# A change to a kernel

A Trainium2 kernel in Tile for eight cores. Each change is traced through the code before it is run; then its result is given, and at the end why.

## The inputs

From the reference program:

~~~python
kernel_name = 'mk_seq_preln_d1_jaxref_r4_cf9b87'
~~~

The reference program's inputs, by name, type and shape, before any split over the cores:

~~~text
L0_attn_input_tensor: bfloat16 [4, 1024, 256]
L0_attn_ln_gamma: bfloat16 [256]
L0_attn_ln_beta: bfloat16 [256]
L0_attn_W_in: bfloat16 [256, 1160]
L0_attn_b_in: bfloat16 [1160]
L0_attn_A_log: bfloat16 [8]
L0_attn_D_skip: bfloat16 [8]
L0_attn_dt_bias: bfloat16 [8]
L0_attn_W_out: bfloat16 [512, 256]
L0_attn_b_out: bfloat16 [256]
L0_ffn_Wr: bfloat16 [8, 256]
L0_ffn_br: bfloat16 [8]
L0_ffn_Wl1: bfloat16 [8, 256, 1024]
L0_ffn_bl1: bfloat16 [8, 1024]
L0_ffn_Wl2: bfloat16 [8, 512, 256]
L0_ffn_bl2: bfloat16 [8, 256]
L0_ffn_biases_N: bfloat16 [8]
~~~

## The kernel

This version passes the check below.

~~~python
import concourse.bass as bass
from concourse import mybir
from concourse.libnrt import PhysicalAddress
from concourse.replica_groups import get_dma_mask_from_physical, logical_to_physical_core_id
F32 = mybir.dt.float32
BF = mybir.dt.bfloat16
ACT = mybir.ActivationFunctionType
OP = mybir.AluOpType
EPS = 1e-5
CAP = 64
NT = 4
ORDERED = {mybir.EngineType.PE, mybir.EngineType.Activation, mybir.EngineType.DVE, mybir.EngineType.Pool}
def input_shard_spec():
    return {"L0_attn_input_tensor": (("core_a", "core_b"), "hbm", None)}
def kernel(tc, ins, outs):
    nc = tc.nc
    V, S, G, PE = nc.vector, nc.scalar, nc.gpsimd, nc.tensor
    out = outs[0]
    x = ins["L0_attn_input_tensor"]
    W_in, W_out = ins["L0_attn_W_in"], ins["L0_attn_W_out"]
    Wl1, Wl2 = ins["L0_ffn_Wl1"], ins["L0_ffn_Wl2"]
    with (
        tc.sbuf_pool(name="const", bufs=1) as cp,
        tc.sbuf_pool(name="work", bufs=2) as wp,
        tc.psum_pool(name="ps", bufs=1) as pp,
    ):
        def ps_t():
            return pp.tile([128, 1024], BF, tag="pt", name="pt", bufs=2)
        def ps_m(shape=(128, 512)):
            return pp.tile(list(shape), F32, tag="mm", name="mm", bufs=6)
        x_sb = cp.tile([128, NT, 256], BF, name="x_sb")
        xv = x[:, :, :].rearrange("b (c p) d -> p (b c) d", p=128)
        nc.sync.dma_start(out=x_sb[:, 0:2, :], in_=xv[:, 0:2, :])
        nc.scalar.dma_start(out=x_sb[:, 2:4, :], in_=xv[:, 2:4, :])
        w_in = cp.tile([128, 2, 1160], BF, name="w_in")
        w_inv = W_in[:, :].rearrange("(k p) n -> p k n", p=128)
        nc.scalar.dma_start(out=w_in[:, :, 512:1160], in_=w_inv[:, :, 512:1160])
        vec = cp.tile([4, 128], BF, name="vec")
        nc.sync.dma_start(out=vec[0:2, :], in_=ins["L0_attn_ln_gamma"][:].rearrange("(k p) -> k p", p=128))
        nc.sync.dma_start(out=vec[2:4, :], in_=ins["L0_attn_ln_beta"][:].rearrange("(k p) -> k p", p=128))
        srow = cp.tile([1, 32], BF, name="srow")
        nc.sync.dma_start(out=srow[:, 0:8], in_=ins["L0_attn_A_log"][:].unsqueeze(0))
        nc.sync.dma_start(out=srow[:, 8:16], in_=ins["L0_attn_D_skip"][:].unsqueeze(0))
        hp = cp.tile([128, 256], BF, name="hp")
        V.memset(hp[:], 0.0)
        PT = cp.tile([128, 2, 2, 8, 128], BF, name="PT")
        G.memset(PT[64:128, :, 0].rearrange("p h e t -> p h (e t)"), 0.0)
        ones = cp.tile([128, 512], BF, name="ones")
        V.memset(ones[:], 1.0)
        o128 = ones[:, 0:128]
        mhalf = cp.tile([128, 4], F32, name="mhalf")
        V.memset(mhalf[:], -0.5)
        one1 = cp.tile([128, 1], F32, name="one1")
        V.memset(one1[:], 0.0)
        brow = cp.tile([128, 1160], BF, name="brow")
        V.memset(brow[:], 0.0)
        nc.sync.dma_start(out=brow[0:1, :], in_=ins["L0_attn_b_in"][:].unsqueeze(0))
        nc.sync.dma_start(out=brow[1:2, 1152:1160], in_=ins["L0_attn_dt_bias"][:].unsqueeze(0))
        w_cc = cp.tile([128, 2, 128], BF, name="w_cc")
        b_cc = cp.tile([128, 128], BF, name="b_cc")
        V.memset(b_cc[:], 0.0)
        for g in range(2):
            nc.sync.dma_start(out=w_cc[:, :, g * 64 : (g + 1) * 64], in_=w_inv[:, :, 1088:1152])
            nc.sync.dma_start(out=b_cc[0:1, g * 64 : (g + 1) * 64], in_=ins["L0_attn_b_in"][1088:1152].unsqueeze(0))
        nc.sync.dma_start(out=w_in[:, :, 0:512], in_=w_inv[:, :, 0:512])
        w_out = cp.tile([128, 4, 256], BF, name="w_out")
        nc.sync.dma_start(out=w_out[:], in_=W_out[:, :].rearrange("(k p) n -> p k n", p=128))
        bl2 = cp.tile([8, 256], BF, name="bl2")
        nc.sync.dma_start(out=bl2[:], in_=ins["L0_ffn_bl2"][:, :])
        wl1 = cp.tile([128, 8, 2, 1024], BF, name="wl1")
        wl2 = cp.tile([128, 8, 4, 256], BF, name="wl2")
        def load_experts(q, part):
            if part & 1:
                nc.sync.dma_start(
                    out=wl1[:, 2 * q : 2 * q + 2, :, :],
                    in_=Wl1[2 * q : 2 * q + 2, :, :].rearrange("e (k p) n -> p e k n", p=128),
                )
            if part & 2:
                nc.sync.dma_start(
                    out=wl2[:, 2 * q : 2 * q + 2, :, :],
                    in_=Wl2[2 * q : 2 * q + 2, :, :].rearrange("e (k p) n -> p e k n", p=128),
                )
        vec2 = cp.tile([64, 128], BF, name="vec2")
        wr = cp.tile([8, 256], BF, name="wr")
        bo = cp.tile([128, 272], BF, name="bo")
        V.memset(bo[:], 0.0)
        nc.sync.dma_start(out=bo[0:1, 0:256], in_=ins["L0_attn_b_out"][:].unsqueeze(0))
        nc.sync.dma_start(out=bo[0:1, 256:264], in_=ins["L0_ffn_br"][:].unsqueeze(0))
        nc.sync.dma_start(out=bo[0:1, 264:272], in_=ins["L0_ffn_br"][:].unsqueeze(0))
        nc.sync.dma_start(out=bo[1:2, 264:272], in_=ins["L0_ffn_biases_N"][:].unsqueeze(0))
        nc.sync.dma_start(out=wr[:], in_=ins["L0_ffn_Wr"][:, :])
        nc.sync.dma_start(out=vec2[:, :], in_=ins["L0_ffn_bl1"][:, :].rearrange("e (m p) -> (e m) p", p=128))
        load_experts(0, 1)
        ident = cp.tile([128, 128], BF, name="ident")
        triU = cp.tile([128, 128], BF, name="triU")
        triS = cp.tile([128, 128], BF, name="triS")
        m1 = cp.tile([128, 128], BF, name="m1")
        triX = cp.tile([128, 128, 8], BF, name="triX")
        iotaX = cp.tile([128, 64, 8], BF, name="iotaX")
        st = cp.tile([128, NT, 6], F32, name="st")
        mv = cp.tile([128, NT, 2], F32, name="mv")
        rv = cp.tile([128, NT], F32, name="rv")
        u = cp.tile([128, NT, 256], BF, name="u")
        nT = cp.tile([128, 2, 512], BF, name="nT")
        vcol = cp.tile([128, 4], F32, name="vcol")
        bc = cp.tile([128, 16], F32, name="bc")
        eA = cp.tile([128, 8], F32, name="eA")
        D_bc = cp.tile([128, 8], BF, name="D_bc")
        dmy = cp.tile([128, 1], F32, name="dmy")
        dt = cp.tile([128, NT, 8], F32, name="dt")
        a = cp.tile([128, NT, 8], BF, name="a")
        ecs = cp.tile([128, 152], F32, name="ecs")
        dtw = cp.tile([128, 2, NT, 8], F32, name="dtw")
        xwF = cp.tile([128, NT, 8, 64], BF, name="xwF")
        DI = cp.tile([128, 8, 128], BF, name="DI")
        xs = cp.tile([128, NT, 8, 64], BF, name="xs")
        xw = cp.tile([128, 3, 8, 64], BF, name="xw")
        dtx = cp.tile([128, NT, 8, 64], BF, name="dtx")
        Bt = cp.tile([128, NT, 64], BF, name="Bt")
        BT = cp.tile([64, 512], BF, name="BT")
        CT = cp.tile([128, 512], BF, name="CT")
        dec = cp.tile([128, NT, 4], F32, name="dec")
        pdec = cp.tile([128, NT, 4], F32, name="pdec")
        H = cp.tile([128, 3, 256], F32, name="H")
        hb = cp.tile([128, NT, 256], BF, name="hb")
        Fb = cp.tile([128, 256], BF, name="Fb")
        aU = cp.tile([128, NT, 128, 8], BF, name="aU")
        M = cp.tile([128, NT, 8, 128], BF, name="M")
        sz = cp.tile([128, NT, 512], BF, name="sz")
        r1 = cp.tile([128, NT], F32, name="r1")
        nm1 = cp.tile([128, NT], F32, name="nm1")
        base = cp.tile([128, NT, 256], F32, name="base")
        vcol2 = cp.tile([128, 64], F32, name="vcol2")
        wrT = cp.tile([128, 2, 16], BF, name="wrT")
        x1 = cp.tile([128, NT, 256], F32, name="x1")
        n2 = cp.tile([128, NT, 256], BF, name="n2")
        ga = [[cp.tile([128, 4, 512], BF, name=f"ga{hf}{j}") for j in range(2)] for hf in range(2)]
        def x2_of(c):
            return ga[c // 2][0][:, 0, c % 2 * 256 : c % 2 * 256 + 256]
        s2 = cp.tile([128, NT, 6], F32, name="s2")
        m2 = cp.tile([128, NT, 2], F32, name="m2")
        def spin(n, w=512):
            pw = ps_m()
            for _ in range(n):
                PE.matmul(pw[:, 0:w], lhsT=o128, rhs=ones[:, 0:w], start=True, stop=True)
        def spin_in(t, n):
            for _ in range(n):
                PE.matmul(t[:, 0:512], lhsT=o128, rhs=ones[:], start=True, stop=True)
        def tok(k, c):
            return nT[:, k, c * 128 : (c + 1) * 128]
        def proj(dst, c, lo, hi):
            PE.matmul(dst, lhsT=tok(0, c), rhs=w_in[:, 0, lo:hi], start=True, stop=False)
            PE.matmul(dst, lhsT=tok(1, c), rhs=w_in[:, 1, lo:hi], start=False, stop=False)
            PE.matmul(dst, lhsT=o128, rhs=brow[:, lo:hi], start=False, stop=True)
        def rows(t):
            return t.rearrange("p h d -> p (h d)")
        def route(logical, target):
            src, dst = logical_to_physical_core_id(logical), logical_to_physical_core_id(target)
            return PhysicalAddress.from_phys(dst), get_dma_mask_from_physical(src, dst)
        shared = [hp[:], *(g[:] for pair in ga for g in pair)]
        with (
            tc.manual_schedule(engines=ORDERED),
            tc.collective(replica_groups=[list(range(8))], shared_outs=shared, sems=5) as cc,
        ):
            G.affine_select(out=ident[:], in_=o128, compare_op=OP.is_equal, fill=0.0, base=0,
                            pattern=[[-1, 128]], channel_multiplier=1)
            G.affine_select(out=triU[:], in_=o128, compare_op=OP.is_ge, fill=0.0, base=0,
                            pattern=[[1, 128]], channel_multiplier=-1)
            G.affine_select(out=m1[:], in_=o128, compare_op=OP.is_gt, fill=0.0, base=0,
                            pattern=[[-1, 128]], channel_multiplier=1)
            S.activation(out=dmy[:], in_=one1[:], func=ACT.Exp)
            for c in range(NT):
                V.bn_stats(out=st[:, c, :], in_=x_sb[:, c, :])
                if c % 2:
                    V.bn_aggr(out=mv[:, c - 1, :], in_=st[:, c - 1, :])
                    V.bn_aggr(out=mv[:, c, :], in_=st[:, c, :])
                    hs = slice(c - 1, c + 1)
                    V.tensor_scalar(out=rv[:, hs], in0=mv[:, hs, 1], scalar1=1.0 + EPS, scalar2=EPS * EPS,
                                    op0=OP.mult, op1=OP.add)
                    G.tensor_tensor(out=rv[:, hs], in0=rv[:, hs], in1=mhalf[:, 0:2], op=OP.pow)
            spin(6)
            pb = ps_m()
            PE.matmul(pb[:, 0:16], lhsT=ones[0:1, 0:128], rhs=srow[:, 0:16], start=True, stop=True)
            pt = ps_t()
            PE.transpose(pt[:, 0:4], vec[:, :], ident[0:4, 0:4])
            V.tensor_copy(out=vcol[:], in_=pt[:, 0:4])
            V.tensor_copy(out=bc[:], in_=pb[:, 0:16])
            V.tensor_copy(out=D_bc[:], in_=pb[:, 8:16])
            V.tensor_scalar(out=r1[:], in0=mv[:, :, 1], scalar1=EPS, scalar2=None, op0=OP.add)
            S.activation(out=eA[:], in_=bc[:, 0:8], func=ACT.Exp)
            S.activation(out=dmy[:], in_=eA[:, 0:1], func=ACT.Softplus)
            G.tensor_copy(out=triX[:], in_=triU[:].unsqueeze(2).to_broadcast([128, 128, 8]))
            G.tensor_tensor(out=DI[:], in0=ident[:].unsqueeze(1).to_broadcast([128, 8, 128]),
                            in1=D_bc[:].unsqueeze(2).to_broadcast([128, 8, 128]), op=OP.mult)
            G.affine_select(out=triS[:], in_=o128, compare_op=OP.is_gt, fill=0.0, base=0,
                            pattern=[[1, 128]], channel_multiplier=-1)
            G.tensor_tensor(out=r1[:], in0=r1[:], in1=mhalf[:], op=OP.pow)
            G.iota(iotaX[:], pattern=[[1, 64], [0, 8]], base=-256, channel_multiplier=0,
                   allow_small_or_imprecise_dtypes=True)
            for hf in range(2):
                pt = ps_t()
                ptv = pt[:].rearrange("p (k t) -> p k t", k=2)
                for c in (2 * hf, 2 * hf + 1):
                    V.tensor_scalar(out=u[:, c, :], in0=x_sb[:, c, :], scalar1=mv[:, c, 0:1],
                                    scalar2=rv[:, c : c + 1], op0=OP.subtract, op1=OP.mult)
                for c in range(2):
                    for k in range(2):
                        PE.transpose(ptv[:, k, c * 128 : (c + 1) * 128],
                                     u[:, 2 * hf + c, k * 128 : (k + 1) * 128], ident[:])
                V.tensor_scalar(out=nT[:, 0, hf * 256 : (hf + 1) * 256], in0=ptv[:, 0, 0:256],
                                scalar1=vcol[:, 0:1], scalar2=vcol[:, 2:3], op0=OP.mult, op1=OP.add)
                S.activation(out=nT[:, 1, hf * 256 : (hf + 1) * 256], in_=ptv[:, 1, 0:256], func=ACT.Identity,
                             scale=vcol[:, 1:2], bias=vcol[:, 3:4])
                if hf == 0:
                    spin(3)
            px = {}
            def x_proj(c):
                px[c] = ps_m()
                proj(px[c][:], c, 512, 1024)
            pdt = ps_m()
            for c in (0, 1):
                proj(pdt[:, c * 8 : c * 8 + 8], c, 1152, 1160)
            x_proj(0)
            for c in (2, 3):
                proj(pdt[:, c * 8 : c * 8 + 8], c, 1152, 1160)
            S.activation(out=dt[:].rearrange("p c h -> p (c h)"), in_=pdt[:, 0:32], func=ACT.Softplus)
            V.scalar_tensor_tensor(out=a[:], in0=dt[:], scalar=-1.0, in1=eA[:].unsqueeze(1).to_broadcast([128, NT, 8]),
                                   op0=OP.mult, op1=OP.mult)
            x_proj(1)
            pBt = ps_m()
            for c in range(2):
                proj(pBt[:, c * 64 : (c + 1) * 64], c, 1024, 1088)
            pcs = ps_m()
            av = a[:].rearrange("p c h -> p (c h)")
            PE.matmul(pcs[:, 96:128], lhsT=m1[:], rhs=av, start=True, stop=False)
            for d in (1, 2, 3):
                PE.matmul(pcs[:, 96 : 128 - 8 * d], lhsT=o128, rhs=av[:, 8 * d : 32], start=False, stop=(d == 3))
            PE.matmul(pcs[:, 0:32], lhsT=triU[:], rhs=av, start=True, stop=True)
            PE.matmul(pcs[:, 32:64], lhsT=m1[:], rhs=av, start=True, stop=True)
            PE.matmul(pcs[:, 64:96], lhsT=o128, rhs=av, start=True, stop=True)
            for d in (1, 2, 3):
                PE.matmul(pcs[:, 120 + 8 * d : 152], lhsT=o128, rhs=av[:, 0 : 32 - 8 * d], start=(d == 1),
                          stop=(d == 3))
            S.activation(out=ecs[:], in_=pcs[:, 0:152], func=ACT.Exp)
            def ec(b, c):
                return ecs[:, 32 * b + 8 * c : 32 * b + 8 * c + 8]
            def a_tri(q, c):
                q.tensor_tensor(out=aU[:, c], in0=triX[:], in1=a[:, c, :].unsqueeze(1).to_broadcast([128, 128, 8]),
                                op=OP.mult)
            a_tri(V, 0)
            a_tri(G, 3)
            V.scalar_tensor_tensor(out=nm1[:], in0=mv[:, :, 0], scalar=-1.0, in1=r1[:], op0=OP.mult, op1=OP.mult)
            V.tensor_scalar(out=r1[:], in0=r1[:], scalar1=1.0, scalar2=None, op0=OP.add)
            def d_mats(c):
                Ls[c] = wp.tile([128, 8, 128], BF, name="L", bufs=4)
                for g in range(2):
                    pD = ps_m()
                    PE.matmul(pD[:], lhsT=m1[:], rhs=aU[:, c, 64 * g : 64 * g + 64, :].rearrange("p t h -> p (t h)"),
                              start=True, stop=True)
                    S.activation(out=Ls[c][:, :, 64 * g : 64 * g + 64], in_=pD[:].rearrange("p (t h) -> p h t", h=8),
                                 func=ACT.Exp)
            Ls = {}
            for b, k in ((0, 3), (1, 1)):
                V.tensor_tensor(out=rows(dtw[:, b]), in0=rows(dt[:]), in1=ecs[:, 32 * k : 32 * k + 32], op=OP.mult)
            for c in (2, 3):
                proj(pBt[:, c * 64 : (c + 1) * 64], c, 1024, 1088)
            S.copy(out=rows(Bt[:]), in_=pBt[:, 0:256])
            def xw_final(c):
                V.tensor_tensor(out=xwF[:, c], in0=px[c][:].rearrange("p (h d) -> p h d", h=8),
                                in1=dtw[:, 0, c, :].unsqueeze(2).to_broadcast([128, 8, 64]), op=OP.mult)
            def xs_copy(c):
                S.copy(out=rows(xs[:, c]), in_=px[c][:])
            def xw_chunk(c):
                G.tensor_tensor(out=xw[:, c], in0=xs[:, c],
                                in1=dtw[:, 1, c, :].unsqueeze(2).to_broadcast([128, 8, 64]), op=OP.mult)
            def dtx_of(c):
                G.tensor_tensor(out=dtx[:, c], in0=xs[:, c],
                                in1=dt[:, c, :].unsqueeze(2).to_broadcast([128, 8, 64]), op=OP.mult)
            x_proj(2)
            d_mats(0)
            x_proj(3)
            for c in range(NT):
                xw_final(c)
                if c < 3:
                    xs_copy(c)
            cc.wait_entry_barrier(synchronizes=shared)
            xw_chunk(0)
            dtx_of(0)
            for c in (1, 2, 3):
                for g in range(2):
                    ps = slice(64 * g, 64 * g + 64)
                    G.tensor_copy(out=pdec[ps, c], in_=ecs[ps, 120 + 8 * c + 4 * g : 124 + 8 * c + 4 * g])
            pF = ps_m()
            def final_state(c):
                for g in range(2):
                    PE.matmul(pF[64 * g : 64 * g + 64, 0:256], lhsT=Bt[:, c, :],
                              rhs=rows(xwF[:, c, 4 * g : 4 * g + 4, :]), start=(c == 0), stop=(c == 3))
            final_state(0)
            final_state(1)
            pB = ps_m()
            for k in range(2):
                PE.matmul(pB[0:64, :], lhsT=w_in[:, k, 1024:1088], rhs=nT[:, k, :], start=(k == 0), stop=False)
            PE.matmul(pB[0:64, :], lhsT=brow[:, 1024:1088], rhs=ones[:], start=False, stop=True)
            final_state(2)
            final_state(3)
            S.copy(out=Fb[:], in_=pF[:, 0:256])
            S.copy(out=BT[:], in_=pB[0:64, :])
            V.tensor_copy(out=dec[0:64], in_=ecs[0:64, 64:96].rearrange("p (c h) -> p c h", h=8)[:, :, 0:4])
            V.tensor_copy(out=dec[64:128], in_=ecs[64:128, 64:96].rearrange("p (c h) -> p c h", h=8)[:, :, 4:8])
            a_tri(V, 1)
            a_tri(V, 2)
            V.tensor_copy(out=wl1[0:1, 2:8:2, 0, 0:1], in_=Fb[0:1, 0:3].unsqueeze(2))
            V.tensor_copy(out=wl2[0:1, 0:8:2, 0, 0:1], in_=Fb[0:1, 0:4].unsqueeze(2))
            load_experts(0, 2)
            for q in (1, 2, 3):
                load_experts(q, 3)
            pC = ps_m()
            for k in range(2):
                PE.matmul(pC[:], lhsT=w_cc[:, k, :], rhs=nT[:, k, :], start=(k == 0), stop=False)
            PE.matmul(pC[:], lhsT=b_cc[:], rhs=ones[:], start=False, stop=True)
            S.copy(out=CT[:], in_=pC[:])
            pz = {}
            def z_proj(c):
                pz[c] = ps_m()
                proj(pz[c][:], c, 0, 512)
            Gms = {}
            def gram2(c):
                pG = ps_m()
                for j in range(2):
                    cs = slice((c + j) * 128, (c + j + 1) * 128)
                    PE.matmul(pG[:, j * 128 : j * 128 + 128], lhsT=BT[:, cs], rhs=CT[0:64, cs], start=(j == 0),
                              stop=(j == 1))
                g2 = wp.tile([128, 2, 128], BF, name="Gm")
                V.tensor_tensor(out=g2[:], in0=pG[:, 0:256].rearrange("p (j t) -> p j t", j=2),
                                in1=triU[:].unsqueeze(1).to_broadcast([128, 2, 128]), op=OP.mult)
                for j in range(2):
                    Gms[c + j] = g2[:, j, :]
            def m_mul(q, c):
                q.tensor_tensor(out=M[:, c, :, :], in0=Ls[c][:],
                                in1=Gms[c].unsqueeze(1).to_broadcast([128, 8, 128]), op=OP.mult)
            def h4(t):
                return t.rearrange("p (h d) -> p h d", h=4)
            pSs = {}
            def state_mm(c):
                pSs[c] = ps_m()
                for g in range(2):
                    PE.matmul(pSs[c][64 * g : 64 * g + 64, 0:256], lhsT=Bt[:, c, :],
                              rhs=rows(xw[:, c, 4 * g : 4 * g + 4, :]), start=True, stop=True)
            def state(c):
                if c == 0:
                    V.tensor_copy(out=H[:, 0, :], in_=pSs[c][:, 0:256])
                else:
                    state_decay(V, c)
                    state_add(c)
            hds = {}
            def state_decay(q, c):
                hds[c] = wp.tile([128, 4, 64], F32, name="ht", bufs=5)
                q.tensor_tensor(out=hds[c][:], in0=h4(H[:, c - 1, :]),
                                in1=dec[:, c, :].unsqueeze(2).to_broadcast([128, 4, 64]), op=OP.mult)
            def state_add(c):
                V.tensor_tensor(out=H[:, c, :], in0=rows(hds[c][:]), in1=pSs[c][:, 0:256], op=OP.add)
            for arm in tc.SwitchCoreId([mybir.EngineType.Pool], n=128):
                if arm.logical % 2:
                    cc.wait_inc(cc.sems[4], route(arm.logical - 1, arm.logical)[1].bit_count(), acquire=[hp[:]])
                else:
                    pa, mask = route(arm.logical, arm.logical + 1)
                    cc.remote_dma(hp[:], Fb[:], remote_sem=cc.sems[4], pid=pa.pnc, routing_id=pa.rid,
                                  dma_engine_mask=mask)
            d_mats(1)
            state_mm(0)
            d_mats(2)
            gram2(0)
            z_proj(0)
            d_mats(3)
            m_mul(V, 0)
            state(0)
            hts = {}
            def hp_decay(c):
                hts[c] = wp.tile([128, 4, 64], F32, name="ht", bufs=5)
                G.tensor_tensor(out=hts[c][:], in0=h4(hp[:]),
                                in1=pdec[:, c, :].unsqueeze(2).to_broadcast([128, 4, 64]), op=OP.mult)
            def make_hb(c, q=V):
                q.tensor_tensor(out=hb[:, c, :], in0=rows(hts[c][:]), in1=H[:, c - 1, :], op=OP.add)
            tis, py, ygs, yTs, pIs, pos_ = {}, {}, {}, {}, {}, {}
            def inter_mm(c):
                cs = slice(c * 128, (c + 1) * 128)
                pIs[c] = [ps_m(), ps_m()]
                for g in range(2):
                    ps = slice(64 * g, 64 * g + 64)
                    st_in = hb[ps, c, :] if c else hp[ps, :]
                    PE.matmul(pIs[c][g][:, 0:256], lhsT=CT[ps, cs], rhs=st_in, start=True, stop=True)
            def inter(c, groups=(0, 1)):
                if 0 in groups:
                    tis[c] = wp.tile([128, 8, 64], BF, name="ti", bufs=4)
                for g in groups:
                    V.tensor_tensor(out=tis[c][:, 4 * g : 4 * g + 4, :], in0=h4(pIs[c][g][:, 0:256]),
                                    in1=ec(0, c)[:, 4 * g : 4 * g + 4].unsqueeze(2).to_broadcast([128, 4, 64]),
                                    op=OP.mult)
            def skip_in(c):
                py[c] = ps_m()
                for h in range(8):
                    PE.matmul(py[c][:, h * 64 : (h + 1) * 64], lhsT=DI[:, h, :], rhs=xs[:, c, h, :], start=(h == 0),
                              stop=False)
            def y_in(c):
                if c not in py:
                    skip_in(c)
                for h in range(8):
                    PE.matmul(py[c][:, h * 64 : (h + 1) * 64], lhsT=M[:, c, h, :], rhs=dtx[:, c, h, :], start=False,
                              stop=False)
            def y_out(c):
                PE.matmul(py[c][:], lhsT=ident[:], rhs=rows(tis[c][:]), start=False, stop=True)
                ygs[c] = wp.tile([128, 512], BF, name="yg")
            def y_gate(c):
                V.tensor_tensor(out=ygs[c][:], in0=py[c][:], in1=sz[:, c, :], op=OP.mult)
            def t_stage(c):
                pt = ps_t()
                for k in range(4):
                    PE.transpose(pt[:, k * 128 : (k + 1) * 128], ygs[c][:, k * 128 : (k + 1) * 128], ident[:])
                yTs[c] = wp.tile([128, 4, 128], BF, name="yT")
                S.copy(out=yTs[c][:].rearrange("p k t -> p (k t)"), in_=pt[:, 0:512])
            def base_of(c):
                if c < 2:
                    S.activation(out=base[:, c, :], in_=x_sb[:, c, :], func=ACT.Identity, scale=r1[:, c : c + 1],
                                 bias=nm1[:, c : c + 1])
                else:
                    G.tensor_scalar(out=base[:, c, :], in0=x_sb[:, c, :], scalar1=r1[:, c : c + 1],
                                    scalar2=nm1[:, c : c + 1], op0=OP.mult, op1=OP.add)
            def z_gate(c):
                S.activation(out=sz[:, c, :], in_=pz[c][:], func=ACT.Silu)
            def o_stage(c):
                po = ps_m()
                for k in range(4):
                    PE.matmul(po[:, 0:256], lhsT=yTs[c][:, k, :], rhs=w_out[:, k, :], start=(k == 0), stop=False)
                PE.matmul(po[:, 0:256], lhsT=o128, rhs=bo[:, 0:256], start=False, stop=True)
                pos_[c] = po
            def x_add(c):
                V.tensor_tensor(out=x1[:, c, :], in0=pos_[c][:, 0:256], in1=base[:, c, :], op=OP.add)
            def bn(c):
                V.bn_stats(out=s2[:, c, :], in_=x1[:, c, :])
            def aggr(c):
                V.bn_aggr(out=m2[:, c, :], in_=s2[:, c, :])
            rs = cp.tile([128, NT], F32, name="rs")
            n2T = cp.tile([128, NT, 2, 128], BF, name="n2T")
            mk = cp.tile([128, NT, 8], BF, name="mk")
            sc = cp.tile([128, NT, 8], F32, name="sc")
            pos = cp.tile([128, NT, 8], BF, name="pos")
            gw = cp.tile([128, NT, 8], BF, name="gw")
            P = cp.tile([128, NT, 64, 8], BF, name="P")
            gT = cp.tile([8, 2, 2, 128], BF, name="gT")
            cnt = cp.tile([1, 32], F32, name="cnt")
            top = cp.tile([1, 8], F32, name="top")
            over = cp.tile([1, 1], mybir.dt.int32, name="over")
            def r_stats(c):
                V.tensor_scalar(out=rs[:, c : c + 1], in0=m2[:, c, 1:2], scalar1=EPS, scalar2=None, op0=OP.add)
                G.tensor_tensor(out=rs[:, c : c + 1], in0=rs[:, c : c + 1], in1=mhalf[:, 0:1], op=OP.pow)
            def r_norm(c):
                V.tensor_scalar(out=n2[:, c, :], in0=x1[:, c, :], scalar1=m2[:, c, 0:1], scalar2=rs[:, c : c + 1],
                                op0=OP.subtract, op1=OP.mult)
            def r_trans(c, q=None):
                pt = ps_t()
                for k in range(2):
                    PE.transpose(pt[:, k * 128 : (k + 1) * 128], n2[:, c, k * 128 : (k + 1) * 128], ident[:])
                src = pt[:, 0:256].rearrange("p (k t) -> p k t", k=2)
                if q is S:
                    S.copy(out=n2T[:, c], in_=src)
                else:
                    V.tensor_copy(out=n2T[:, c], in_=src)
            def r_top(c):
                o = ps_m()[:, 0:16]
                PE.matmul(o, lhsT=o128, rhs=bo[:, 256:272], start=True, stop=False)
                for k in range(2):
                    PE.matmul(o, lhsT=n2T[:, c, k, :], rhs=wrT[:, k, :], start=False, stop=(k == 1))
                mx = wp.tile([128, 8], F32, name="mx")
                V.max(out=mx[:], in_=o[:, 8:16])
                V.tensor_tensor(out=mk[:, c, :], in0=o[:, 8:16], in1=mx[:, 1:2].to_broadcast([128, 8]), op=OP.is_ge)
                V.tensor_copy(out=sc[:, c, :], in_=o[:, 0:8])
            def r_rank(c):
                pk = ps_m()
                PE.matmul(pk[:, 0:8], lhsT=triS[:], rhs=mk[:, c, :], start=True, stop=True)
                V.scalar_tensor_tensor(out=pos[:, c, :], in0=mk[:, c, :], scalar=-256.0, in1=pk[:, 0:8],
                                       op0=OP.mult, op1=OP.add)
            def counts(hf):
                pk = ps_m()
                PE.matmul(pk[:, 0:16], lhsT=o128, rhs=mk[:, 2 * hf : 2 * hf + 2, :].rearrange("p c e -> p (c e)"),
                          start=True, stop=True)
                V.tensor_copy(out=cnt[:, 16 * hf : 16 * hf + 16], in_=pk[0:1, 0:16])
                if hf == 0:
                    return
                V.max(out=top[:], in_=cnt[:])
                V.tensor_scalar(out=over[:], in0=top[:, 0:1], scalar1=CAP + 0.5, scalar2=None, op0=OP.is_gt)
            def r_slots(c):
                V.tensor_tensor(out=P[:, c], in0=iotaX[:], in1=pos[:, c, :].unsqueeze(1).to_broadcast([128, 64, 8]),
                                op=OP.is_equal)
            ths = {}
            def gates_in(c):
                ms = wp.tile([128, 8], F32, name="ms")
                sS = wp.tile([128, 1], F32, name="sS")
                ths[c] = wp.tile([128, 8], F32, name="th")
                V.scalar_tensor_tensor(out=ms[:], in0=sc[:, c, :], scalar=-0.5, in1=mk[:, c, :],
                                       op0=OP.mult, op1=OP.mult, accum_out=sS[:])
                S.activation(out=ths[c][:], in_=sc[:, c, :], func=ACT.Tanh, bias=sS[:])
            def gates_out(c):
                th = ths[c]
                V.tensor_scalar(out=th[:], in0=th[:], scalar1=0.5, scalar2=0.5, op0=OP.mult, op1=OP.add)
                V.tensor_tensor(out=gw[:, c, :], in0=th[:], in1=mk[:, c, :], op=OP.mult)
            def r_gather(c):
                hf, i = c // 2, c % 2
                if i == 0:
                    xgs[hf] = wp.tile([128, 8, 2, 2, 64], BF, name="xg")
                for k in range(2):
                    pg = pp.tile([128, 512], F32, tag="pt", name="pg", bufs=2)
                    PE.matmul(pg[:], lhsT=n2[:, c, k * 128 : (k + 1) * 128], rhs=rows(P[:, c]), start=True, stop=True)
                    src = pg[:].rearrange("p (c e) -> p e c", e=8)
                    if k:
                        S.copy(out=xgs[hf][:, :, k, i, :], in_=src)
                    else:
                        V.tensor_copy(out=xgs[hf][:, :, k, i, :], in_=src)
            def r_pw(c):
                G.tensor_tensor(out=P[:, c], in0=P[:, c], in1=gw[:, c, :].unsqueeze(1).to_broadcast([128, 64, 8]),
                                op=OP.mult)
            def r_pt(c):
                hf, i = c // 2, c % 2
                ps = slice(64 * i, 64 * i + 64)
                pt = ps_t()
                for e in range(8):
                    PE.transpose(pt[ps, e * 128 : (e + 1) * 128], P[:, c, :, e], ident[:])
                S.copy(out=rows(PT[ps, hf, i]), in_=pt[ps, :])
            def r_gt(hf):
                pt = pp.tile([128, 1024], BF, tag="mm", name="gtp", bufs=6)
                for i in range(2):
                    PE.transpose(pt[0:8, i * 128 : (i + 1) * 128], gw[:, 2 * hf + i, :], ident[:])
                S.copy(out=gT[:, hf].rearrange("p i t -> p (i t)"), in_=pt[0:8, 0:256])
            ys, hTs, acc, xgs = {}, {}, {}, {}
            def up(hf, e):
                xe = xgs[hf][:, e].rearrange("p k i c -> p k (i c)")
                pa, pb = ps_m(), ps_m()
                for m in range(4):
                    for k in range(2):
                        PE.matmul(pa[:, m * 128 : (m + 1) * 128], lhsT=wl1[:, e, k, m * 128 : (m + 1) * 128],
                                  rhs=xe[:, k, :], start=(k == 0), stop=(k == 1))
                for m in range(4):
                    for k in range(2):
                        PE.matmul(pb[:, m * 128 : (m + 1) * 128],
                                  lhsT=wl1[:, e, k, 512 + m * 128 : 512 + (m + 1) * 128],
                                  rhs=xe[:, k, :], start=(k == 0), stop=(k == 1))
                hT = hTs[hf, e] = wp.tile([128, 4, 128], BF, name="hT")
                for m in range(4):
                    sa = wp.tile([128, 128], BF, name="sa", bufs=4)
                    j = e * 8 + m
                    S.activation(out=sa[:], in_=pa[:, m * 128 : (m + 1) * 128], func=ACT.Silu,
                                 bias=vcol2[:, j : j + 1])
                    V.scalar_tensor_tensor(out=hT[:, m, :], in0=pb[:, m * 128 : (m + 1) * 128],
                                           scalar=vcol2[:, j + 4 : j + 5], in1=sa[:], op0=OP.add, op1=OP.mult)
            def down(hf, e):
                p = pp.tile([128, 512], F32, tag="pt", name="pd", bufs=2)
                hT = hTs.pop((hf, e))
                for m in range(4):
                    PE.matmul(p[:, 0:256], lhsT=hT[:, m, :], rhs=wl2[:, e, m, :], start=(m == 0), stop=(m == 3))
                ys[hf, e] = wp.tile([128, 256], BF, name="ys", bufs=3)
                S.copy(out=ys[hf, e][:], in_=p[:, 0:256])
            def scat(hf, e):
                if e == 0:
                    acc[hf] = ps_m()
                    for i in range(2):
                        PE.matmul(acc[hf][:, i * 256 : i * 256 + 256], lhsT=gT[:, hf, i, :], rhs=bl2[:], start=(i == 0),
                                  stop=False)
                for i in range(2):
                    PE.matmul(acc[hf][:, i * 256 : i * 256 + 256], lhsT=PT[:, hf, i, e, :], rhs=ys[hf, e][:],
                              start=False, stop=(e == 7 and i == 1))
                if e == 7:
                    V.tensor_tensor(out=ga[hf][0][:, 0, :], in0=acc[hf][:],
                                    in1=x1[:, 2 * hf : 2 * hf + 2, :].rearrange("p c d -> p (c d)"), op=OP.add)
            def overflow():
                over_r = nc.values_load(over[:, :], min_val=0, max_val=1)
                with tc.If(over_r > 0):
                    iotaY = aU[:, 0, 0:64, :]
                    V.tensor_scalar(out=iotaY, in0=iotaX[:], scalar1=float(CAP), scalar2=None, op0=OP.add)
                    P2 = aU[:, 1].rearrange("p (i s) e -> p i s e", i=2)
                    xg2 = M[:, 0:2].rearrange("p a (z k) (i s) -> p (a z) k i s", k=2, i=2)
                    PT2 = M[:, 2]
                    hT2 = M[:, 3, 0:4, :]
                    sa2 = aU[:, 2, 0:64, :].rearrange("p t h -> p (t h)")
                    pt2 = aU[:, 2, 96:112, :].rearrange("p t h -> p (t h)")
                    ys2 = aU[:, 2, 64:96, :].rearrange("p t h -> p (t h)")
                    for hf in range(2):
                        dst = (lambda c: x1[:, c, :]) if hf else x2_of
                        for i in range(2):
                            c = 2 * hf + i
                            V.tensor_tensor(out=P2[:, i], in0=iotaY,
                                            in1=pos[:, c, :].unsqueeze(1).to_broadcast([128, 64, 8]),
                                            op=OP.is_equal)
                            for k in range(2):
                                pg = ps_m()
                                PE.matmul(pg[:], lhsT=n2[:, c, k * 128 : (k + 1) * 128], rhs=rows(P2[:, i]),
                                          start=True, stop=True)
                                V.tensor_copy(out=xg2[:, :, k, i, :], in_=pg[:].rearrange("p (c e) -> p e c", e=8))
                            V.tensor_tensor(out=P2[:, i], in0=P2[:, i],
                                            in1=gw[:, c, :].unsqueeze(1).to_broadcast([128, 64, 8]), op=OP.mult)
                        pt = ps_t()
                        for i in range(2):
                            for e in range(8):
                                PE.transpose(pt[64 * i : 64 * i + 64, e * 128 : (e + 1) * 128], P2[:, i, :, e], ident[:])
                        S.copy(out=PT2.rearrange("p e t -> p (e t)"), in_=pt[:])
                        with tc.For_i(0, 8, 1) as e:
                            pa, pb = ps_m(), ps_m()
                            for m in range(8):
                                for k in range(2):
                                    PE.matmul((pb if m > 3 else pa)[:, m % 4 * 128 : m % 4 * 128 + 128],
                                              lhsT=wl1[:, bass.ds(e, 1), k, m * 128 : (m + 1) * 128].rearrange("p a m -> p (a m)"),
                                              rhs=xg2[:, bass.ds(e, 1), k].rearrange("p a i s -> p (a i s)"),
                                              start=(k == 0), stop=(k == 1))
                            for m in range(4):
                                ms = slice(m * 128, (m + 1) * 128)
                                S.activation(out=sa2[:, ms], in_=pa[:, ms], func=ACT.Silu,
                                             bias=vcol2[:, bass.ds(e * 8 + m, 1)])
                                V.scalar_tensor_tensor(out=hT2[:, m, :], in0=pb[:, ms],
                                                       scalar=vcol2[:, bass.ds(e * 8 + m + 4, 1)],
                                                       in1=sa2[:, ms], op0=OP.add, op1=OP.mult)
                            p = ps_m()
                            for m in range(4):
                                PE.matmul(p[:, 0:256], lhsT=hT2[:, m, :],
                                          rhs=wl2[:, bass.ds(e, 1), m, :].rearrange("p a m -> p (a m)"), start=(m == 0),
                                          stop=(m == 3))
                            S.copy(out=ys2, in_=p[:, 0:256])
                            V.tensor_copy(out=pt2, in_=PT2[:, bass.ds(e, 1), :].rearrange("p a t -> p (a t)"))
                            for i in range(2):
                                ps = slice(64 * i, 64 * i + 64)
                                pa = ps_m()
                                PE.matmul(pa[:, 0:256], lhsT=pt2[ps, :],
                                          rhs=ys2[ps, :], start=True, stop=True)
                                V.tensor_tensor(out=dst(2 * hf + i), in0=pa[:, 0:256], in1=dst(2 * hf + i),
                                                op=OP.add)
            ov = out[:, :, :].rearrange("b s d -> (b s) d").rearrange("(r c p) d -> p r c d", r=8, p=128)
            def send(hf):
                for arm in tc.SwitchCoreId([mybir.EngineType.Pool, mybir.EngineType.SP], n=128):
                    r = arm.logical % 8
                    first = arm.logical - r
                    if r == 0:
                        for j in range(2):
                            n = sum(route(first + k, first)[1].bit_count() for k in range(max(4 * j, 1), 4 * j + 4))
                            cc.wait_inc(cc.sems[2 * hf + j], n, acquire=[ga[hf][j][:]])
                        for j in range(2):
                            gv = ga[hf][j][:].rearrange("p r (c d) -> p r c d", c=2)
                            for i in range(2):
                                nc.sync.dma_start(out=ov[:, 4 * j : 4 * j + 4, 2 * hf + i], in_=gv[:, :, i])
                    else:
                        pa, mask = route(arm.logical, first)
                        cc.remote_dma(ga[hf][r // 4][:, r % 4, :], ga[hf][0][:, 0, :], remote_sem=cc.sems[2 * hf + r // 4],
                                      pid=pa.pnc, routing_id=pa.rid, dma_engine_mask=mask)
            hp_decay(1)
            dtx_of(1)
            make_hb(1)
            m_mul(V, 1)
            inter_mm(0)
            y_in(0)
            z_proj(1)
            inter(0)
            inter_mm(1)
            xw_chunk(1)
            hp_decay(2)
            hp_decay(3)
            y_out(0)
            y_in(1)
            inter(1)
            z_gate(0)
            z_gate(1)
            gram2(2)
            y_out(1)
            xs_copy(3)
            base_of(0)
            xw_chunk(2)
            dtx_of(2)
            y_gate(0)
            y_gate(1)
            state_mm(1)
            t_stage(0)
            m_mul(V, 2)
            t_stage(1)
            base_of(1)
            o_stage(0)
            dtx_of(3)
            base_of(2)
            base_of(3)
            G.memset(PT[0:64, :, 1].rearrange("p h e t -> p h (e t)"), 0.0)
            x_add(0)
            o_stage(1)
            pt = ps_t()
            PE.transpose(pt[:, 0:64], vec2[:, :], ident[0:64, 0:64])
            for k in range(2):
                PE.transpose(pt[:, 64 + k * 8 : 72 + k * 8], wr[:, k * 128 : (k + 1) * 128], ident[0:8, 0:8])
            bn(0)
            x_add(1)
            aggr(0)
            r_stats(0)
            bn(1)
            aggr(1)
            r_stats(1)
            z_proj(2)
            z_gate(2)
            z_proj(3)
            z_gate(3)
            r_norm(0)
            state_decay(V, 1)
            r_norm(1)
            r_trans(0, S)
            state_add(1)
            state_mm(2)
            r_trans(1)
            V.tensor_copy(out=vcol2[:], in_=pt[:, 0:64])
            V.tensor_copy(out=wrT[:].rearrange("p k (b e) -> p k b e", b=2),
                          in_=pt[:, 64:80].rearrange("p (k e) -> p k e", k=2).unsqueeze(2).to_broadcast([128, 2, 2, 8]))
            r_top(0)
            spin(1)
            r_top(1)
            r_rank(0)
            r_slots(0)
            spin(1)
            r_rank(1)
            r_gather(0)
            r_slots(1)
            r_gather(1)
            gates_in(0)
            gates_in(1)
            up(0, 0)
            make_hb(2)
            gates_out(0)
            gates_out(1)
            r_pw(0)
            r_pw(1)
            m_mul(G, 3)
            counts(0)
            steps = [(hf, e) for hf in range(2) for e in range(8)]
            hooks = {(0, 0): lambda: (inter_mm(2), y_in(2), inter(2)),
                     (1, 0): lambda: (y_out(2), state(2), make_hb(3), r_pt(0), y_gate(2)),
                     (1, 1): lambda: r_pt(1),
                     (2, 0): lambda: (t_stage(2), inter_mm(3), y_in(3), inter(3), r_gt(0)),
                     (2, 1): lambda: (o_stage(2), x_add(2), bn(2), aggr(2), r_stats(2)),
                     (3, 0): lambda: (y_out(3), y_gate(3), r_norm(2)),
                     (3, 1): lambda: (t_stage(3), r_trans(2)),
                     (4, 0): lambda: (o_stage(3), r_top(2), x_add(3), bn(3), aggr(3), r_stats(3)),
                     (4, 1): lambda: (r_rank(2), r_slots(2)),
                     (5, 0): lambda: r_norm(3),
                     (5, 1): lambda: (r_trans(3), r_gather(2)),
                     (6, 0): lambda: r_top(3),
                     (6, 1): lambda: (r_rank(3), r_slots(3), counts(1)),
                     (7, 0): lambda: (r_gather(3), gates_in(2), gates_in(3)),
                     (8, 0): lambda: (gates_out(2), gates_out(3), r_pw(2), r_pw(3)),
                     (9, 0): lambda: (r_gt(1), r_pt(2)),
                     (9, 1): lambda: r_pt(3)}
            for n in range(18):
                if 0 < n < 16:
                    up(*steps[n])
                if (n, 0) in hooks:
                    hooks[n, 0]()
                if 1 <= n < 17:
                    down(*steps[n - 1])
                if n >= 2:
                    scat(*steps[n - 2])
                if (n, 1) in hooks:
                    hooks[n, 1]()
                if n == 9:
                    overflow()
                    send(0)
            send(1)
~~~

## The check

Each version is built for the chip and then run in the instruction-level simulator with its race detector on. The run must end, and the outputs must be finite and agree with the reference within bounds. A version can fail by a data race, a semaphore race, a deadlock, NaN or inf, wrong values, a read of memory that it has not written, or a refusal by the build. The simulator fills memory that was never written with NaN and refuses most reads of bytes that still belong to an earlier tile. Tile gives a tile its slot at its first write; tiles of one tag take their slots in the order in which the code first writes them, while other ready work may be reordered; a deadlock over slots is found when the kernel is built.

## Change 1, to the kernel above

~~~diff
--- before.py
+++ after.py
@@ -323,15 +323,24 @@
             def z_proj(c):
                 pz[c] = ps_m()
                 proj(pz[c][:], c, 0, 512)
+            def base_of(c):
+                if c == 0:
+                    S.activation(out=base[:, c, :], in_=x_sb[:, c, :], func=ACT.Identity, scale=r1[:, c : c + 1],
+                                 bias=nm1[:, c : c + 1])
+                else:
+                    G.tensor_scalar(out=base[:, c, :], in0=x_sb[:, c, :], scalar1=r1[:, c : c + 1],
+                                    scalar2=nm1[:, c : c + 1], op0=OP.mult, op1=OP.add)
             Gms = {}
-            def gram2(c):
-                pG = ps_m()
+            pGs = {}
+            def gram2_mm(c):
+                pG = pGs[c] = ps_m()
                 for j in range(2):
                     cs = slice((c + j) * 128, (c + j + 1) * 128)
                     PE.matmul(pG[:, j * 128 : j * 128 + 128], lhsT=BT[:, cs], rhs=CT[0:64, cs], start=(j == 0),
                               stop=(j == 1))
+            def gram2_mask(c):
                 g2 = wp.tile([128, 2, 128], BF, name="Gm")
-                V.tensor_tensor(out=g2[:], in0=pG[:, 0:256].rearrange("p (j t) -> p j t", j=2),
+                V.tensor_tensor(out=g2[:], in0=pGs[c][:, 0:256].rearrange("p (j t) -> p j t", j=2),
                                 in1=triU[:].unsqueeze(1).to_broadcast([128, 2, 128]), op=OP.mult)
                 for j in range(2):
                     Gms[c + j] = g2[:, j, :]
@@ -369,8 +378,10 @@
             d_mats(1)
             state_mm(0)
             d_mats(2)
-            gram2(0)
+            gram2_mm(0)
+            gram2_mask(0)
             z_proj(0)
+            base_of(0)
             d_mats(3)
             m_mul(V, 0)
             state(0)
@@ -418,13 +429,6 @@
                     PE.transpose(pt[:, k * 128 : (k + 1) * 128], ygs[c][:, k * 128 : (k + 1) * 128], ident[:])
                 yTs[c] = wp.tile([128, 4, 128], BF, name="yT")
                 S.copy(out=yTs[c][:].rearrange("p k t -> p (k t)"), in_=pt[:, 0:512])
-            def base_of(c):
-                if c < 2:
-                    S.activation(out=base[:, c, :], in_=x_sb[:, c, :], func=ACT.Identity, scale=r1[:, c : c + 1],
-                                 bias=nm1[:, c : c + 1])
-                else:
-                    G.tensor_scalar(out=base[:, c, :], in0=x_sb[:, c, :], scalar1=r1[:, c : c + 1],
-                                    scalar2=nm1[:, c : c + 1], op0=OP.mult, op1=OP.add)
             def z_gate(c):
                 S.activation(out=sz[:, c, :], in_=pz[c][:], func=ACT.Silu)
             def o_stage(c):
@@ -531,9 +535,10 @@
                     PE.transpose(pt[0:8, i * 128 : (i + 1) * 128], gw[:, 2 * hf + i, :], ident[:])
                 S.copy(out=gT[:, hf].rearrange("p i t -> p (i t)"), in_=pt[0:8, 0:256])
             ys, hTs, acc, xgs = {}, {}, {}, {}
-            def up(hf, e):
+            ups = {}
+            def up_mm(hf, e):
                 xe = xgs[hf][:, e].rearrange("p k i c -> p k (i c)")
-                pa, pb = ps_m(), ps_m()
+                pa, pb = ups[hf, e] = ps_m(), ps_m()
                 for m in range(4):
                     for k in range(2):
                         PE.matmul(pa[:, m * 128 : (m + 1) * 128], lhsT=wl1[:, e, k, m * 128 : (m + 1) * 128],
@@ -543,6 +548,8 @@
                         PE.matmul(pb[:, m * 128 : (m + 1) * 128],
                                   lhsT=wl1[:, e, k, 512 + m * 128 : 512 + (m + 1) * 128],
                                   rhs=xe[:, k, :], start=(k == 0), stop=(k == 1))
+            def up_act(hf, e):
+                pa, pb = ups.pop((hf, e))
                 hT = hTs[hf, e] = wp.tile([128, 4, 128], BF, name="hT")
                 for m in range(4):
                     sa = wp.tile([128, 128], BF, name="sa", bufs=4)
@@ -653,9 +660,9 @@
             m_mul(V, 1)
             inter_mm(0)
             y_in(0)
+            inter_mm(1)
             z_proj(1)
             inter(0)
-            inter_mm(1)
             xw_chunk(1)
             hp_decay(2)
             hp_decay(3)
@@ -664,24 +671,23 @@
             inter(1)
             z_gate(0)
             z_gate(1)
-            gram2(2)
             y_out(1)
-            xs_copy(3)
-            base_of(0)
+            gram2_mm(2)
             xw_chunk(2)
             dtx_of(2)
             y_gate(0)
             y_gate(1)
             state_mm(1)
             t_stage(0)
+            gram2_mask(2)
             m_mul(V, 2)
             t_stage(1)
+            xs_copy(3)
             base_of(1)
             o_stage(0)
-            dtx_of(3)
             base_of(2)
             base_of(3)
-            G.memset(PT[0:64, :, 1].rearrange("p h e t -> p h (e t)"), 0.0)
+            dtx_of(3)
             x_add(0)
             o_stage(1)
             pt = ps_t()
@@ -695,69 +701,81 @@
             bn(1)
             aggr(1)
             r_stats(1)
+            V.tensor_copy(out=vcol2[:], in_=pt[:, 0:64])
+            V.tensor_copy(out=wrT[:].rearrange("p k (b e) -> p k b e", b=2),
+                          in_=pt[:, 64:80].rearrange("p (k e) -> p k e", k=2).unsqueeze(2).to_broadcast([128, 2, 2, 8]))
             z_proj(2)
             z_gate(2)
             z_proj(3)
-            z_gate(3)
             r_norm(0)
             state_decay(V, 1)
             r_norm(1)
             r_trans(0, S)
+            z_gate(3)
+            m_mul(G, 3)
             state_add(1)
+            make_hb(2)
             state_mm(2)
             r_trans(1)
-            V.tensor_copy(out=vcol2[:], in_=pt[:, 0:64])
-            V.tensor_copy(out=wrT[:].rearrange("p k (b e) -> p k b e", b=2),
-                          in_=pt[:, 64:80].rearrange("p (k e) -> p k e", k=2).unsqueeze(2).to_broadcast([128, 2, 2, 8]))
+            inter_mm(2)
             r_top(0)
-            spin(1)
+            y_in(2)
             r_top(1)
             r_rank(0)
             r_slots(0)
             spin(1)
             r_rank(1)
+            r_slots(1)
+            state_decay(G, 2)
+            spin(1)
             r_gather(0)
-            r_slots(1)
             r_gather(1)
+            spin(2)
             gates_in(0)
             gates_in(1)
-            up(0, 0)
-            make_hb(2)
+            up_mm(0, 0)
+            inter(2)
             gates_out(0)
             gates_out(1)
             r_pw(0)
             r_pw(1)
-            m_mul(G, 3)
-            counts(0)
+            state_add(2)
+            make_hb(3)
+            up_act(0, 0)
             steps = [(hf, e) for hf in range(2) for e in range(8)]
-            hooks = {(0, 0): lambda: (inter_mm(2), y_in(2), inter(2)),
-                     (1, 0): lambda: (y_out(2), state(2), make_hb(3), r_pt(0), y_gate(2)),
-                     (1, 1): lambda: r_pt(1),
-                     (2, 0): lambda: (t_stage(2), inter_mm(3), y_in(3), inter(3), r_gt(0)),
-                     (2, 1): lambda: (o_stage(2), x_add(2), bn(2), aggr(2), r_stats(2)),
-                     (3, 0): lambda: (y_out(3), y_gate(3), r_norm(2)),
-                     (3, 1): lambda: (t_stage(3), r_trans(2)),
-                     (4, 0): lambda: (o_stage(3), r_top(2), x_add(3), bn(3), aggr(3), r_stats(3)),
-                     (4, 1): lambda: (r_rank(2), r_slots(2)),
-                     (5, 0): lambda: r_norm(3),
-                     (5, 1): lambda: (r_trans(3), r_gather(2)),
-                     (6, 0): lambda: r_top(3),
-                     (6, 1): lambda: (r_rank(3), r_slots(3), counts(1)),
-                     (7, 0): lambda: (r_gather(3), gates_in(2), gates_in(3)),
-                     (8, 0): lambda: (gates_out(2), gates_out(3), r_pw(2), r_pw(3)),
-                     (9, 0): lambda: (r_gt(1), r_pt(2)),
-                     (9, 1): lambda: r_pt(3)}
+            hooks = {(0, 1): lambda: (y_out(2), y_gate(2)),
+                     (0, 2): lambda: r_pt(0),
+                     (1, 1): lambda: (inter_mm(3), y_in(3), t_stage(2), inter(3)),
+                     (1, 2): lambda: (r_pt(1), counts(0)),
+                     (2, 1): lambda: (o_stage(2), y_out(3), r_gt(0), x_add(2), bn(2), y_gate(3), aggr(2), r_stats(2)),
+                     (3, 1): lambda: (t_stage(3), r_norm(2)),
+                     (3, 2): lambda: r_trans(2),
+                     (4, 1): lambda: (o_stage(3), x_add(3), bn(3), aggr(3), r_stats(3)),
+                     (4, 2): lambda: r_top(2),
+                     (5, 1): lambda: (r_rank(2), r_norm(3)),
+                     (5, 2): lambda: (r_trans(3), r_slots(2)),
+                     (6, 1): lambda: r_gather(2),
+                     (6, 2): lambda: r_top(3),
+                     (7, 0): lambda: (r_rank(3), r_slots(3)),
+                     (7, 1): lambda: (gates_in(2), gates_in(3)),
+                     (7, 2): lambda: (r_gather(3), counts(1)),
+                     (8, 1): lambda: (gates_out(2), gates_out(3), r_pw(2), r_pw(3)),
+                     (9, 1): lambda: (r_gt(1), r_pt(2)),
+                     (9, 2): lambda: r_pt(3)}
+            def hook(n, k):
+                if (n, k) in hooks:
+                    hooks[n, k]()
             for n in range(18):
                 if 0 < n < 16:
-                    up(*steps[n])
-                if (n, 0) in hooks:
-                    hooks[n, 0]()
+                    up_mm(*steps[n])
+                    hook(n, 0)
+                    up_act(*steps[n])
+                hook(n, 1)
                 if 1 <= n < 17:
                     down(*steps[n - 1])
                 if n >= 2:
                     scat(*steps[n - 2])
-                if (n, 1) in hooks:
-                    hooks[n, 1]()
+                hook(n, 2)
                 if n == 9:
                     overflow()
                     send(0)
~~~

### Trace

1. Hunks in order.
 - `base_of` moves up; c == 0 stays on `S` and c = 1, 2, 3 go to `G`. `gram2` splits into `gram2_mm` (pool tag "mm") and `gram2_mask` (tag "Gm").
 - `base_of(0)` is issued after `z_proj(0)`.
 - The old `base_of` is deleted.
 - `up` splits into `up_mm` (two "mm" tiles, kept in `ups`) and `up_act` (tags "hT", "sa").
 - `inter_mm(1)` moves ahead of `z_proj(1)`.
 - `gram2_mm(2)`, `gram2_mask(2)`, `xs_copy(3)` and `dtx_of(3)` move; `G.memset(PT[0:64, :, 1]...)` is deleted.
 - The `vcol2`/`wrT` copies move up; `z_gate(3)`, `m_mul(G, 3)`, `make_hb(2)`, `inter_mm(2)` and `y_in(2)` move; `state_decay(G, 2)`, `state_add(2)` and `make_hb(3)` are placed by hand; the spins change.
 - The hook table has three positions per trip, and the loop uses `hook(n, k)`.

2. `base_of(0)` reads `x_sb`, `r1[:, 0:1]` and `nm1[:, 0:1]`. Both columns are finished by the V instructions after `a_tri(G, 3)`, ending in `V.tensor_scalar(out=r1[:], ... scalar1=1.0`. That is ahead of the new place. `base_of(1)` on G has only SBUF operands, so the PSUM ban on GpSimd does not touch it. Closed.

3. Does the gram split leave a mask too late? `gram2_mask(2)` comes directly before `m_mul(V, 2)`, and `m_mul(G, 3)` comes later, so `Gms[2]` and `Gms[3]` exist. Tag "Gm" has two slots and two tiles are made. Closed by `gram2_mask(2)`.

4. "mm" slots (6) around the moved `inter_mm(1)`. Held on arrival: `px[3]` (until `xs_copy(3)`), `pz[0]`, two of `pIs[0]`, and `py[0]`: five. `inter_mm(1)` asks for two more, so the second waits for a release. Can it come? `inter(0)` on V reads `pIs[0]`; ahead of it on V are `make_hb(1)` and `m_mul(V, 1)`, neither needing a later PE instruction. Both `pIs[0]` tiles go free, and the second is needed by `pz[1]`. Held then: `px[3]`, `pz[0]`, `py[0]`, two `pIs[1]`, `pz[1]`: six.
 `y_in(1)` asks for `py[1]`. `z_gate(0)` on S frees `pz[0]`, and `inter(1)` on V frees `pIs[1]`; neither depends on `y_in(1)`. No cycle.

5. Continuing: `gram2_mm(2)` and `state_mm(1)` join `px[3]`, `py[0]`, `py[1]`: five. `y_gate(0)` and `y_gate(1)` precede `gram2_mask(2)` on V and need only the earlier `y_out` calls and `sz`. `xs_copy(3)` on S follows the `t_stage` copies, which need only those gates. `o_stage(0)`, `o_stage(1)`, `z_proj(2)` and `z_proj(3)` then find slots, because `x_add` and `z_gate` release theirs.

6. Middle section. Held across it: `pSs[2]` (until `state_add(2)`), two `pIs[2]` (until `inter(2)`), and `py[2]` (until `y_gate(2)`): four. The two remaining slots serve `r_top`, `r_rank` and `spin` in turn; each reader on V comes directly after its PE write. `pz[3]` is freed by `z_gate(3)`, which waits on S only for the `r_trans(0, S)` copy, issued on PE before `inter_mm(2)`.
 `up_mm(0, 0)` takes the last two slots. Afterwards `inter(2)` frees two on V. `state_add(2)` needs `hds[2]` from G, where `state_decay(G, 2)` precedes `r_pw(0)`. It reads `H[:, 1]`, written by `state_add(1)`. No cycle.
 Tag "ht": `hts` 1 to 3 and `hds` 1 and 2 make five of five slots.

7. Loop, first trips. n = 0: `y_out(2)`, `y_gate(2)`, `r_pt(0)`. n = 1: `up_mm(0,1)`, `up_act`, `inter_mm(3)`, `y_in(3)`, `t_stage(2)`, `inter(3)`, then `down(0,0)`, `r_pt(1)`, `counts(0)`. The two tiles of `up_mm(0,1)`, two `pIs[3]` and `py[3]` make five, before `counts(0)` asks for its own. n = 2: the third "hT" needs the first released, and `down(0,0)` was issued in trip 1. `r_gt(0)` is in (2, 1), ahead of `scat(0, 0)`, which reads `gT`.

8. Middle and last trips. `r_slots(2)` is at (5, 2) before `r_gather(2)` at (6, 1); `r_slots(3)` at (7, 0) before `r_gather(3)` at (7, 2); `up_mm(1, 0)` at n = 8 follows both. `r_pw` at (8, 1) follows the gathers that read `P`. `counts(1)` at (7, 2) writes `over` before `overflow()` at n = 9. `r_gt(1)`, `r_pt(2)` and `r_pt(3)` in trip 9 precede `scat(1, 0)` at n = 10. n = 17 reaches `scat(1, 7)`. The order holds.

9. The deleted memset: who else writes `PT[0:64, :, 1]`? The tile is `[128, 2, 2, 8, 128]`, indexed partition, hf, i, e, t. Its writers now are `G.memset(PT[64:128, :, 0]...)`, which covers partitions 64 to 127 for i = 0, and `S.copy(out=rows(PT[ps, hf, i]), ...)` with `ps = slice(64 * i, 64 * i + 64)`.
 By hand: `r_pt(0)` gives partitions 0 to 63 of [0, 0]; `r_pt(1)` partitions 64 to 127 of [0, 1]; `r_pt(2)` and `r_pt(3)` do the same for hf = 1. With the kept memset, i = 0 is complete. For i = 1, partitions 0 to 63 have no writer at either hf. `overflow()` uses `PT2 = M[:, 2]`, not `PT`.

10. Is that half read? `scat(0, 0)` in trip n = 2 issues `PE.matmul(acc[hf][:, i * 256 : ...], lhsT=PT[:, hf, i, e, :], rhs=ys[hf, e][:], ...)` on all 128 partitions. For i = 1 the contraction takes the 64 unwritten rows. A matmul computes `lhsT.T @ rhs`, as the Trainium skill's TensorE page states, so every output sums over those rows. The `ys` rows 0 to 63 belong to the i = 0 slots and are ordinary values; a zero there would not help either, since NaN times zero is NaN.
 `PT` is in the bufs=1 pool "const", its only tile at those bytes, so no earlier tile's bytes are involved. The simulator's fill there is NaN. Columns 256 to 511 of `acc[0]` become NaN, then `ga[0][0]` through the final `V.tensor_tensor`, then the output.

11. Remaining places: `vcol2` and `wrT` are copied before `r_top(0)` and `up_act(0, 0)`, and their `pt` tile is released sooner. `dtx_of(3)` follows `xs_copy(3)`. The semaphore code in `send` is untouched. Nothing else is found.

12. Weighing: no slot cycle shows in the build, and no new race, since the moved dependencies go through tracked tiles. The missing zero of `PT[0:64, :, 1]` is met on every schedule and core, in the first `scat`. The cause is an unwritten half tile; because such memory is filled with NaN instead of being refused, the expected symptom is NaN in the matmul result. A report worded as a never-written read is the nearest alternative.

Verdict before the run: it produces NaN or inf (chance of passing: 3 in 100).

### Result

The version read memory that it had not written, or went out of bounds.

~~~text
concourse.bass_interp.WorkerFailure: Worker process crashed during simulation: 1 (exit code 1), 2 (exit code 1), 3 (exit code 1), 4 (exit code 1), 5 (exit code 1), 6 (exit code 1), 7 (exit code 1), 8 (exit code 1)
Worker 1 raised RuntimeError: Attempt to read data for sbuf tensor PT_116 (id: 11) accessed memory that's partially uninitialized
(The other workers' errors are in this exception's `raised`, and on stderr.)
~~~

## Trying a fix

Steps 9 and 10 found this fault: `PT_116` is the tile `PT`, and its partitions 0 to 63 at i = 1 are the uninitialized part. All eight workers stop. Step 12 named this report as the alternative to NaN. The deleted `G.memset` must be supplied before `scat(0, 0)`.

~~~diff
--- before.py
+++ after.py
@@ -689,4 +689,5 @@
             base_of(3)
             dtx_of(3)
+            G.memset(PT[0:64, :, 1].rearrange("p h e t -> p h (e t)"), 0.0)
             x_add(0)
             o_stage(1)
~~~

The memset zeroes partitions 0 to 63 of i = 1 for both halves, and the kept memset and the four `r_pt` copies cover the rest. It takes no slot, and Pool needs nothing new to reach it. Every `scat` then reads written rows. The remaining risk is a value or race fault in the later hooks that this stop hid; their order of writes and reads holds, and the build accepted the slots. Chance of passing: 92 in 100.

The patched version passed the check.

The run confirms that the restored `G.memset` removes the refusal and that the rest of change 1 passes with it; the patched version was not run on a chip. The patch cures the fault. It gives up one part of the change, the removal of this Pool instruction, which now stands directly after `dtx_of(3)` instead of directly after `base_of(3)`. Beside the first `PT` memset would be another place, not tried.

## Why change 1 failed

The deciding rule comes from the check: a plain matmul's read of memory that the version has not written fails it. Before the change, the memset after `base_of(3)` wrote those rows ahead of the loop.

Zero is also the value that the sum needs there. A chip would be harmed (not run): the Trainium skill's TensorE page says that a matmul computes `lhsT.T @ rhs`, so leftover bytes in 64 rows, multiplied by `ys`, enter the i = 1 result unless they happen to be zero.

The trace in hindsight. The verdict before the run had the right cause but the wrong symptom: it expected NaN, and the simulator refused the read itself. Step 9 decided it by listing the writers of `PT` per partition half.

Step 10 is false in "Columns 256 to 511 of `acc[0]` become NaN": the run stopped at the read, before any such product. Step 12 is false in "filled with NaN instead of being refused": the message shows a refusal. Both rested on a guess at how the checker treats the fill, although the stated check lists a read of unwritten memory as its own failure.

The conclusion of steps 4 to 7 that no slot cycle forms, and the hook order of step 8, are supported by the patched version, which keeps those lines and passes in the simulator; a pass does not confirm the slot counts themselves. No second fault showed.

To carry over. When a change drops a memset, list the remaining writers of that tile per partition range and index, and compare them with the bytes that each later read spans. In this simulator, expect a plain matmul's read of SBUF bytes without a writer to be refused rather than carried on as NaN.
